# A change to a kernel

A Trainium2 kernel in raw Bass. Each change is traced through the code before it is run; then its result is given, and at the end why.

## The inputs

From the reference program:

~~~python
kernel_name = 'mk_seq_postln_d4_jaxref_r8_6eb67b'
~~~

The reference program's inputs, by name, type and shape:

~~~text
L0_attn_x: float32 [16, 256, 128]
L0_attn_Wq: float32 [128, 128]
L0_attn_bq: float32 [128]
L0_attn_Wk: float32 [128, 128]
L0_attn_bk: float32 [128]
L0_attn_Wv: float32 [128, 128]
L0_attn_bv: float32 [128]
L0_attn_Wo: float32 [128, 128]
L0_attn_bo: float32 [128]
L0_ffn_router_w: float32 [128, 8]
L0_ffn_w1: float32 [8, 128, 512]
L0_ffn_b1: float32 [8, 512]
L0_ffn_w2: float32 [8, 512, 128]
L0_ffn_b2: float32 [8, 128]
L1_attn_W: float32 [384, 128]
L1_attn_b: float32 [384]
L1_ffn_W_r: float32 [128, 128]
L1_ffn_W_k: float32 [128, 128]
L1_ffn_W_v: float32 [128, 128]
L1_ffn_mu_r: float32 [128]
L1_ffn_mu_k: float32 [128]
L2_attn_Wq: float32 [128, 128]
L2_attn_Wk: float32 [128, 128]
L2_attn_Wv: float32 [128, 128]
L2_attn_Wo: float32 [128, 128]
L2_ffn_W_r: float32 [128, 128]
L2_ffn_W_k: float32 [128, 128]
L2_ffn_W_v: float32 [128, 128]
L2_ffn_mu_r: float32 [128]
L2_ffn_mu_k: float32 [128]
L3_attn_W_q: float32 [128, 64]
L3_attn_W_k: float32 [128, 64]
L3_attn_W_v: float32 [128, 64]
L3_attn_W_o: float32 [64, 128]
L3_ffn_gate_w: float32 [16, 128]
L3_ffn_w1: float32 [16, 128, 512]
L3_ffn_w2: float32 [16, 512, 128]
~~~

## The kernel

This version passes the check below. Parts that the changes do not touch are left out, as marked.

~~~python
from contextlib import ExitStack
import numpy as np
import concourse.bass as bass
from concourse import mybir
P = 128
D = 128
SEQS = 16
S = 256
TILES = SEQS * S // P
HEADS = 16
DH = D // HEADS
SLOTS = 4
EPS = 1e-5
E0 = 8
F = 512
FC = F // P
# ... lines 17 to 35 left out
class Seq:
    def __init__(self, n, slot, least, turn):
        self.n, self.slot, self.least, self.turn = n, slot, least, turn
    def back(self, k):
        return self.n - (k if isinstance(self.n, int) else min(k, self.least))
def sweep(eng, lags, step, n=SEQS, lead=0):
    def peeled(s):
        step(lambda k: Seq(s - k, (s - k) % SLOTS, s - k, (s - k) // SLOTS) if 0 <= s - k < n else None)
    first = lags - 1 + lead
    full = n - first
    for s in range(first):
        peeled(s)
    with eng.Fori(0, full // SLOTS) as i:
        for c in range(SLOTS):
            s0 = first + c
            step(lambda k: Seq(SLOTS * i + (s0 - k), (s0 - k) % SLOTS, s0 - k,
                               i + (s0 - k) // SLOTS))
    for s in range(first + full // SLOTS * SLOTS, n + lags - 1):
        peeled(s)
# ... lines 55 to 66 left out
def wait(eng, sem, n):
    if isinstance(n, int) and n <= 0:
        return
    eng.wait_ge(sem, n)
def wait_apart(eng, sem, n, passed):
    wait(eng, sem, n)
    eng.sem_inc(passed, 1)
def post_norm_stack(nc, x, mats, cols, rows, router0, pack0,
                    w_l3, wo_l3, gate, pack3, out):
    with ExitStack() as ctx:
        def sb(name, shape, dt=F32, at=ctx):
            return at.enter_context(nc.sbuf_tensor(name, shape, dt))
        def sem(name):
            return ctx.enter_context(nc.semaphore(name))
# ... lines 81 to 163 left out
        passed = sem("passed")
# ... lines 165 to 251 left out
        def norm_apply(dve, q, done, of=None, bank=None, rows=None):
            of = of or every
            dve.wait_ge(of.ln_rs, done + q.n + 1)
            for t in range(2):
                row = of.res[q.slot][:, t:t + 1, :] if bank is None else bank[:, t * P:t * P + P].unsqueeze(1)
                to = rows[:, t:t + 1, 0:D] if rows is not None else xg[:, bass.ds(2 * q.n + t, 1), :]
                nc.vector.tensor_scalar(to, row,
                                        of.mv[q.slot][:, t, 0:1], of.rstd[q.slot][:, t, :],
                                        ALU.subtract, ALU.mult).then_inc(of.ln_x, 1)
# ... lines 261 to 264 left out
        def heads_sync(sp, a, g, n, routed):
            def step(at):
# ... lines 267 to 274 left out
                if (q := at(1)):
# ... lines 276 to 278 left out
                    wait_apart(sp, ts_ps, 16 * (a + q.back(3)), passed)
                    sp.dma_start(qs[q.slot][MAX_AT::DH, :, :].rearrange("r h k -> r (h k)"),
                                 zt[:, 0:S // 2].bitcast(BF16)).then_inc(stacked[q.slot], 16)
                    for part in range(3):
                        wait_apart(sp, parts_sb, 3 * (a + q.n) + part + 1, passed)
# ... lines 284 to 288 left out
                if routed and (q := at(6)):
                    wait_apart(sp, ln_x, 2 * (n + q.n + 1), passed)
                    wait_apart(sp, scattered[q.slot], 64 * q.turn, passed)
# ... lines 292 to 300 left out
        def heads_tensor(pe, a, g, causal, layer, routed):
# ... lines 302 to 375 left out
            def between(at, j, u):
                if (j, u) == (0, 0) and (q := at(0)):
                    wait(pe, v_sb, 2 * (a + q.back(1)))
                    wait(pe, ont_sb, a + q.back(4))
# ... lines 380 to 392 left out
                if (j, u) == (1, 1) and (q := at(3)):
# ... lines 394 to 397 left out
                    wait_apart(pe, m_parts, 4 * (a + q.n + 1), passed)
# ... lines 399 to 481 left out
        def heads_scalar(act, a, g, causal, routed):
# ... lines 483 to 490 left out
            def step(at):
                for j in range(8):
# ... lines 493 to 503 left out
                    if j == 1 and (q := at(3)):
                        act.wait_ge(mt_ps, a + q.n + 1)
                        wait(act, ts_ps, 16 * (a + q.back(1)))
# ... lines 507 to 522 left out
                    if j == 7 and (q := at(4)):
                        act.wait_ge(ont_ps, a + q.n + 1)
                        wait(act, y_ps, a + q.back(1))
                        nc.scalar.copy(ont[q.slot % 2][:, :], p0[:, 0:S]).then_inc(ont_sb, 1)
                    if routed and j == 3 and (q := at(6)):
                        act.wait_ge(xrt_ps, q.n + 1)
                        wait(act, lg_ps, q.back(1))
# ... lines 530 to 533 left out
        def heads_vector(dve, a, n, causal, layer, routed):
            def row_max(q, j):
                b, qt = j // 2, j % 2
                if j == 0:
                    wait(dve, m_parts, 4 * (a + q.back(1)))
# ... lines 539 to 544 left out
            def split_max(q):
# ... lines 546 to 548 left out
                wait(dve, mt_ps, a + q.back(1))
                nc.vector.tensor_scalar(mp[s][:, :, :, 0, :], mx[s][:, :, :, :], -1.0, None,
                                        ALU.mult).then_inc(m_parts, 1)
                dve.wait_ge(m_parts, k + 1)
                nc.vector.scalar_tensor_tensor(mr[s][:, :, :, :], mx[s][:, :, :, :], -1.0, mp[s][:, :, :, 0, :],
                                               ALU.mult, ALU.subtract).then_inc(m_parts, 1)
# ... lines 555 to 559 left out
            def step(at):
                for j in range(8):
# ... lines 562 to 565 left out
                    if j == 4 and (q := at(5)):
                        dve.wait_ge(y_ps, a + q.n + 1)
                        wait(dve, ln_x, 2 * (n + q.back(3)))
                        y = p1[:, S:2 * S].rearrange("p (t d) -> p t d", t=2)
                        if layer == 0:
                            dve.wait_ge(xb_sb, q.n + 1)
                            nc.vector.tensor_tensor(res[q.slot][:, :, :], y, xb[q.slot][:, :, :],
                                                    ALU.add).then_inc(res_sb, 1)
                        else:
                            nc.vector.tensor_tensor(res[q.slot][:, :, :], y,
                                                    xg[:, bass.ds(2 * q.n, 2), :], ALU.add).then_inc(res_sb, 1)
                    if j == 4 and (q := at(5)):
                        norm_stats(dve, q, n)
                    if j == 2 and (q := at(1)):
                        dve.wait_ge(v_ps, a + q.n + 1)
                        for t in range(2):
                            v = p0[:, t * P:t * P + P].rearrange("p (h d) -> p h d", h=HEADS)
                            dst = va[q.slot][:, t, :, 0:DH]
                            if layer == 0:
                                nc.vector.tensor_tensor(dst, v, row("bv0").rearrange("p (h d) -> p h d", h=HEADS),
                                                        ALU.add).then_inc(v_sb, 1)
                            else:
                                nc.vector.tensor_copy(dst, v).then_inc(v_sb, 1)
                    if j == 6 and (q := at(4)):
                        dve.wait_ge(ot_ps, a + q.n + 1)
                        for t, bank in ((0, p0), (1, p1)):
                            o = bank[:, :].rearrange("p (h d) -> p h d", d=32)
                            r = rc[q.slot % 2][:, t, :]
                            if layer == 2:
                                nc.vector.tensor_scalar(r.unsqueeze(2), o[:, :, DH:DH + 1], 1e-12, None,
# ... lines 596 to 598 left out
                            else:
                                nc.vector.reciprocal(r.unsqueeze(2), o[:, :, DH:DH + 1]).then_inc(o_rc2, 1)
                        for t, bank in ((0, p0), (1, p1)):
                            dve.wait_ge(o_rc2, 2 * (a + q.n) + t + 1)
                            o = bank[:, :].rearrange("p (h d) -> p h d", d=32)
                            nc.vector.tensor_tensor(on[q.slot % 2][:, t, :].rearrange("p (h d) -> p h d", h=HEADS),
                                                    o[:, :, 0:DH],
                                                    rc[q.slot % 2][:, t, :].unsqueeze(2).to_broadcast([P, HEADS, DH]),
                                                    ALU.mult).then_inc(o_nrm, 1)
                    if j == 5 and (q := at(5)):
                        norm_apply(dve, q, n)
# ... lines 610 to 618 left out
            sweep(dve, 9 if routed else 6, step, lead=SLOTS if routed else 0)
        def heads_pool(pool, a, n, layer, routed):
            for i in range(SLOTS if layer == 0 else 0):
                nc.gpsimd.memset(qs[i][:, :, :].rearrange("p h k -> p (h k)").bitcast(F32), 0.0).then_inc(stack_zero, 1)
            def step(at):
# ... lines 624 to 626 left out
                if routed and (q := at(8)):
                    wait_apart(pool, wt_sb, 5 * (q.n + 1), passed)
                    number(pool, q, 0, xr[q.slot][:, :, :, D:D + 1])
                    scatter(pool, q, 0, xr[q.slot][:, 0], xs0)
                if layer == 0 and (q := at(3)):
# ... lines 632 to 634 left out
                    wait(pool, res_sb, q.back(3))
                    for t in range(2):
                        ins = nc.gpsimd.tensor_tensor(xb[q.slot][:, t:t + 1, :], xg[:, bass.ds(2 * q.n + t, 1), :],
                                                      row("bo0").unsqueeze(1), ALU.add)
# ... lines 639 to 643 left out
            sweep(pool, 9 if routed else 6, step)
        pt0, pt1, pm0, pm1, po0, po1 = (b[:, i, :] for b in (pt, pm, po) for i in range(2))
# ... lines 646 to 658 left out
        def single_tensor(pe, g, n):
            def step(at):
                first = at(0)
                at = behind(at, 1)
                if (q := at(3)):
                    s = q.slot % 2
                    pe.wait_ge(vn_sb, 2 * (q.n + 1))
                    wait(pe, ln_x, 2 * (n + q.back(1)))
                    for i in range(2):
                        y = (po0, po1)[s][:, i * P:i * P + P]
# ... lines 669 to 675 left out
                if (q := at(1)):
                    s = q.slot % 2
                    pe.wait_ge(kq_sb, 2 * (q.n + 1))
                    wait(pe, e1_sb, 2 * q.back(1))
# ... lines 680 to 694 left out
            sweep(pe, 6, step)
        def single_scalar(act, g, n):
            def step(at):
# ... lines 698 to 700 left out
                if (q := at(2)):
# ... lines 702 to 704 left out
                    wait(act, res_sb, n + q.back(1))
                    for t in range(2):
                        nc.scalar.mul(vn[s][:, t, :], v1[s][:, t, :], inv1[s][:, t:t + 1]).then_inc(vn_sb, 1)
                if (q := at(1)):
                    s = q.slot % 2
                    act.wait_ge(s1_nb, 2 * q.n + 2)
                    wait(act, res_sb, n + q.back(1))
# ... lines 712 to 715 left out
                if (q := at(0)):
                    act.wait_ge(kq_ps, q.n + 1)
                    wait(act, s1_ps, q.back(1))
                    for i, b in enumerate(("bq1", "bk1")):
                        nc.scalar.activation(kq[q.slot % 2][:, i, :], p1[:, i * S:i * S + S], ACT.Identity,
                                             bias=col(b)).then_inc(kq_sb, 1)
            sweep(act, 6, step)
        def single_vector(dve, n):
            def step(at):
                at = behind(at, 1)
                if (q := at(2)):
                    s = q.slot % 2
# ... lines 728 to 733 stand in the diff
                    nc.vector.tensor_reduce(m1[s][:, :], (pt1, pm1)[s][:, :].rearrange("p (t k) -> p t k", t=2), AX.X,
                                            ALU.max).then_inc(s1_nb, 1)
                    dve.wait_ge(s1_nb, 2 * q.n + 1)
                    nc.vector.tensor_scalar(nb1[s][:, :], m1[s][:, :], -1.0 / D, None,
                                            ALU.mult).then_inc(s1_nb, 1)
                if (q := at(0)):
                    s = q.slot % 2
                    dve.wait_ge(v1_ps, q.n + 1)
# ... lines 742 to 749 stand in the diff
        with ExitStack() as mem:
            rs = [sb(f"rs{i}", [P, 2, D], F32, mem) for i in range(SLOTS)]
            kr = [sb(f"kr{i}", [P, S], F32, mem) for i in range(2)]
            ka = [sb(f"ka{i}", [P, S], F32, mem) for i in range(2)]
            gv = [sb(f"gv{i}", [P, 2, D], F32, mem) for i in range(2)]
        mix_w, r_ps, k_ps = sem("mix_w"), sem("r_ps"), sem("k_ps")
        r_sb, kr_sb, ka_sb, vf_ps, gv_sb = sem("r_sb"), sem("kr_sb"), sem("ka_sb"), sem("vf_ps"), sem("gv_sb")
        def mixing_weights(act):
# ... lines 758 to 765 left out
        def mixing_tensor(pe, a, g, n, layer):
# ... lines 767 to 794 left out
            sweep(pe, 4, step)
        def mixing_scalar(act, a, g, layer):
            def step(at):
                if (q := at(0)):
                    copy_xt(act, q, g)
                if (q := at(1)):
                    s = q.slot % 2
                    act.wait_ge(k_ps, a + q.n + 1)
                    wait(act, ka_sb, a + q.back(1))
                    nc.scalar.activation(kr[s][:, :], pt0[:, 0:S], ACT.Relu).then_inc(kr_sb, 1)
                    act.wait_ge(r_ps, a + q.n + 1)
                    wait(act, gv_sb, a + q.back(3))
# ... lines 807 to 809 left out
                    wait(act, vf_ps, a + q.back(1))
                    nc.scalar.activation(ka[s][:, :], kr[s][:, :], ACT.Square).then_inc(ka_sb, 1)
            sweep(act, 4, step)
        def mixing_vector(dve, a, n):
            def step(at):
                if (q := at(3)):
                    norm_apply(dve, q, n)
                if (q := at(2)):
                    s = q.slot % 2
                    dve.wait_ge(vf_ps, a + q.n + 1)
                    nc.vector.tensor_tensor(gv[s][:, :, :], pt1[:, 0:S].rearrange("p (t d) -> p t d", t=2),
                                            rs[q.slot][:, :, :], ALU.mult).then_inc(gv_sb, 1)
                    dve.wait_ge(gv_sb, a + q.n + 1)
                    nc.vector.tensor_tensor(res[q.slot][:, :, :], gv[s][:, :, :], xg[:, bass.ds(2 * q.n, 2), :],
                                            ALU.add).then_inc(res_sb, 1)
                    norm_stats(dve, q, n)
            sweep(dve, 4, step)
        def mixing_pool(pool, n):
# ... lines 828 to 830 left out
            sweep(pool, 4, step)
# ... lines 832 to 850 left out
        def linear_sync(sp, g, n):
            def step(at):
                if (q := at(0)):
                    load_x(sp, q, g, n)
                if (q := at(6)):
                    wait_apart(sp, ln_x, 2 * (n + q.n + 1), passed)
                    sp.dma_start(yd3[bass.ds(SPARE + q.n * S, S), :].rearrange("(t p) d -> p t d", p=P),
                                 rows3[q.slot][:, :, 0:D]).then_inc(rows_moved[q.slot], 16)
            sweep(sp, 7, step)
        def linear_tensor(pe, g, n, a):
            logits, ranks = pm0[:, S:S + 2 * E3], pm1[:, S:S + 2 * E3]
            def step(far):
# ... lines 863 to 866 left out
                if (q := at(2)):
# ... lines 868 to 873 left out
                    pe.matmul(po0[:, 0:LD], am[s][:, 0, :], k0, start=True, stop=True)
                    pe.matmul(po0[:, LD:2 * LD], am[s][:, 1, :], k0, start=True, stop=False)
                    pe.matmul(po0[:, LD:2 * LD], am[s][:, 2, :], k1, start=False, stop=True).then_inc(o3_ps, 1)
# ... lines 877 to 895 left out
                if (q := at(2)):
# ... lines 897 to 899 left out
                    pe.transpose(po1[:, 0:P], o3[q.slot % 2][:, :, :].rearrange("p t d -> p (t d)"),
                                 ident[:, :]).then_inc(ot3_ps, 1)
                if (q := far(5)):
# ... lines 903 to 906 left out
                    pe.transpose(po0[:, S:S + P], rows3[q.slot][:, 0, 0:D], ident[:, :])
                    pe.transpose(po0[:, S + P:2 * S], rows3[q.slot][:, 1, 0:D], ident[:, :]).then_inc(xrt_ps, 1)
# ... lines 909 to 920 left out
                if (q := at(2)):
# ... lines 922 to 925 left out
                    for t in range(2):
                        last = pe.matmul((pm1, po1)[t][:, t * P:t * P + P], ot3[q.slot % 2][t * LD:t * LD + LD, :],
# ... lines 928 to 939 left out
            sweep(pe, 8, step)
        def linear_scalar(act, g, a):
            def step(far):
# ... lines 943 to 947 left out
                if (q := at(2)):
                    act.wait_ge(ot3_ps, q.n + 1)
                    wait(act, y3_ps, q.back(1))
                    nc.scalar.copy(ot3[q.slot % 2][:, :], po1[:, 0:P]).then_inc(ot3_sb, 1)
                if (q := far(5)):
                    act.wait_ge(xrt_ps, a + q.n + 1)
                    wait(act, lg_ps, a + q.back(1))
                    nc.scalar.copy(xrt[q.slot % 2][:, :], po0[:, S:2 * S]).then_inc(xrt_sb, 1)
                if (q := at(0)):
                    s = q.slot % 2
                    act.wait_ge(t3_ps, q.n + 1)
                    wait(act, a3_ps, q.back(1))
                    nc.scalar.copy(vt3[s][LD:P, :], p1[0:LD, 0:S]).then_inc(vt3_sb, 1)
                    wait(act, el_sb, 2 * q.back(1))
# ... lines 962 to 965 left out
                    wait(act, tok_sb, q.back(1))
# ... lines 967 to 970 left out
        def linear_vector(dve, n, a):
            logits, ranks = pm0[:, S:S + 2 * E3], pm1[:, S:S + 2 * E3]
            def step(far):
# ... lines 974 to 980 left out
                if (q := at(2)):
# ... lines 982 to 984 left out
                    nc.vector.tensor_tensor(o3[s][:, :, :], po0[:, 0:2 * LD].rearrange("p (t d) -> p t d", t=2),
                                            inv3[q.slot][:, :].unsqueeze(2).to_broadcast([P, 2, LD]),
                                            ALU.mult).then_inc(o3_sb, 1)
                routing(1, 0)
                if (q := at(1)):
                    s = q.slot % 2
                    dve.wait_ge(a3_ps, q.n + 1)
                    nc.vector.tensor_tensor(am[s][:, 0:2, :], pt1[:, 0:S].rearrange("p (a b) -> p a b", a=2),
                                            upto[:, :, :], ALU.mult).then_inc(am_sb, 1)
                    nc.vector.tensor_tensor(am[s][:, 2, :], pt1[:, S:S + P], upto[:, 0, :], ALU.mult).then_inc(am_sb, 1)
                routing(2, 1)
                if (q := at(1)):
                    dve.wait_ge(z3_ps, q.n + 1)
                    nc.vector.tensor_tensor(zq[s][:, :, :], pm0[:, 0:2 * LD].rearrange("p (t d) -> p t d", t=2),
                                            tok[q.slot][:, :, 0, :], ALU.mult).then_inc(zq_sb, 1)
                routing(3, 2)
                if (q := at(1)):
                    dve.wait_ge(zq_sb, q.n + 1)
                    nc.vector.tensor_reduce(den[s][:, :], zq[s][:, :, :], AX.X, ALU.add).then_inc(den_sb, 1)
# ... lines 1004 to 1011 left out
                if (q := at(0)):
                    s = q.slot % 2
                    dve.wait_ge(el_sb, 2 * q.n + 1)
                    nc.vector.scalar_tensor_tensor(qt3[s][LD:P, :], p1[LD:P, 0:S], 0.0, elt[s][LD:P, :], ALU.max,
                                                   ALU.add).then_inc(qt3_sb, 1)
                routing(5, 5)
                if (q := at(0)):
                    dve.wait_ge(el_sb, 2 * q.n + 2)
                    nc.vector.scalar_tensor_tensor(tok[q.slot][:, :, :, :].rearrange("p a b c -> p (a b c)"),
                                                   pt0[:, 0:S], 0.0, el[s][:, :], ALU.max, ALU.add).then_inc(tok_sb, 1)
                routing(None, 6)
                if (q := at(3)):
                    wait(dve, xrt_ps, a + q.back(3))
# ... lines 1025 to 1037 left out
        def linear_pool(pool, n, a):
            def step(at):
                if (q := at(8)):
                    wait_apart(pool, place_sb, a + q.n + 1, passed)
# ... lines 1042 to 1064 left out
        def choose(dve, q, a, E, choices, bank, part):
            s, k = q.slot % 2, a + q.n
            if part == 0:
                dve.wait_ge(lg_ps, k + 1)
                nc.vector.tensor_copy(lg[s][:, :, 0:E], bank.rearrange("p (t e) -> p t e", t=2)
                                      ).then_inc(lg_sb, 1)
            elif part == 1:
                wait_apart(dve, lg_sb, k + 1, passed)
                for t in range(2):
                    nc.vector.max(top[s][:, t, :], lg[s][:, t, 0:E]).then_inc(top_sb, 1)
            elif part == 2:
                for t in range(2):
                    wait_apart(dve, top_sb, 2 * k + 1 + t, passed)
# ... lines 1078 to 1087 left out
            elif part == 5:
                dve.wait_ge(oh_sb, 4 * (k + 1))
                if choices == 2:
                    nc.vector.tensor_tensor(sel[q.slot][:, :, 0:E], oh[s][:, 0, :, 0:E], oh[s][:, 1, :, 0:E],
                                            ALU.add).then_inc(sel_sb, 1)
# ... lines 1093 to 1098 left out
        def put(dve, q, a, E, choices, base, bank, part):
            s, k = q.slot % 2, a + q.n
            sd = a // SEQS + k
            r = bank.rearrange("p (t e) -> p t e", t=2)
# ... lines 1103 to 1105 left out
            if part == 0:
                dve.wait_ge(seen_sb, sd + 1)
                dve.wait_ge(sel_sb, k + 1)
                nc.vector.tensor_tensor(run[s][:, 0:E], seen[q.slot][:, 0:E], sel[q.slot][:, 0, 0:E],
                                        ALU.add).then_inc(sel2_sb, 1)
            elif part == 1:
                dve.wait_ge(sel2_sb, k + 1)
                nc.vector.tensor_tensor(seen[(q.slot + 1) % SLOTS][:, 0:E], run[s][:, 0:E],
                                        sel[q.slot][:, 1, 0:E], ALU.add).then_inc(seen_sb, 1)
            elif choices == 2:
                e2 = sm[s][:, 0, :]
                if part == 2:
                    dve.wait_ge(rank_ps, k + 1)
                    nc.vector.tensor_tensor(rank[s][:, :, 0:E], r, base[:, :, :], ALU.add).then_inc(rank_sb, 1)
                    dve.wait_ge(eg_sb, k + 1)
                    nc.vector.tensor_tensor(gs[s][:, :, 0:E], eg[s][:, :, 0:E], oh[s][:, 1, :, 0:E],
                                            ALU.mult).then_inc(wt_sb, 1)
                elif part == 3:
                    dve.wait_ge(rank_sb, k + 1)
                    for i in range(2):
                        nc.vector.tensor_tensor(pick[s][:, i, :, 0:E], oh[s][:, i, :, 0:E], rank[s][:, :, 0:E],
                                                ALU.mult).then_inc(pick_sb, 1)
                    dve.wait_ge(wt_sb, w0 + 1)
                    nc.vector.tensor_reduce(e2, gs[s][:, :, 0:E], AX.X, ALU.add).then_inc(wt_sb, 1)
                elif part == 4:
                    dve.wait_ge(pick_sb, 2 * (k + 1))
                    nc.vector.tensor_reduce(both, pick[s][:, :, :, 0:E], AX.X, ALU.add).then_inc(pl_sb, 1)
                    dve.wait_ge(wt_sb, w0 + 2)
                    nc.vector.tensor_scalar(sm[s][:, 1, :], e2, 1.0, None, ALU.add).then_inc(wt_sb, 1)
                elif part == 5:
# ... lines 1136 to 1139 left out
                    nc.vector.reciprocal(xr[q.slot][:, 0, :, D + 1:D + 2], sm[s][:, 1, :].unsqueeze(2)).then_inc(wt_sb, 1)
                elif part == 6:
                    dve.wait_ge(wt_sb, w0 + 4)
                    nc.vector.tensor_tensor(xr[q.slot][:, 1, :, D + 1:D + 2], e2.unsqueeze(2),
                                            xr[q.slot][:, 0, :, D + 1:D + 2], ALU.mult).then_inc(wt_sb, 1)
            else:
                keep, lost, all_e, inv_e = (sm[s][:, i, :] for i in range(4))
                if part == 2:
                    dve.wait_ge(rank_ps, k + 1)
                    nc.vector.tensor_tensor(pick[s][:, 0, :, 0:E], oh[s][:, 0, :, 0:E], r,
                                            ALU.mult).then_inc(rank_sb, 1)
                    nc.vector.tensor_tensor(pick[s][:, 1, :, 0:E], oh[s][:, 0, :, 0:E], base[:, :, :],
                                            ALU.mult).then_inc(pick_sb, 1)
                    dve.wait_ge(eg_sb, k + 1)
                    nc.vector.tensor_reduce(all_e, eg[s][:, :, 0:E], AX.X, ALU.add).then_inc(wt_sb, 1)
                elif part == 3:
                    dve.wait_ge(rank_sb, k + 1)
                    dve.wait_ge(pick_sb, 2 * SEQS + q.n + 1)
                    nc.vector.tensor_reduce(both, pick[s][:, :, :, 0:E], AX.X, ALU.add).then_inc(pl_sb, 1)
                    dve.wait_ge(wt_sb, w0 + 1)
                    nc.vector.reciprocal(inv_e, all_e).then_inc(wt_sb, 1)
                elif part == 4:
                    dve.wait_ge(pl_sb, k + 1)
                    nc.vector.tensor_scalar(keep, pl[s][:, 0, :], float(CAP3), None, ALU.is_le).then_inc(wt_sb, 1)
                    nc.vector.scalar_tensor_tensor(pl[s][:, 2, :], pl[s][:, 0, :], float(CAP3), pl[s][:, 1, :],
                                                   ALU.min, ALU.add).then_inc(wt_sb, 1)
                elif part == 5:
                    dve.wait_ge(wt_sb, w0 + 4)
                    nc.vector.tensor_tensor(lost, pl[s][:, 2, :], dump[:, of_seq], ALU.subtract).then_inc(wt_sb, 1)
                    nc.vector.tensor_tensor(rows3[q.slot][:, :, D + 1:D + 2], inv_e.unsqueeze(2), keep.unsqueeze(2),
                                            ALU.mult).then_inc(wt_sb, 1)
                elif part == 6:
                    dve.wait_ge(wt_sb, w0 + 6)
                    nc.vector.tensor_tensor(pl[s][:, 3, :], lost, keep, ALU.mult).then_inc(wt_sb, 1)
                elif part == 7:
                    dve.wait_ge(wt_sb, w0 + 7)
                    wait(dve, scattered[q.slot], 64 * (SEQS // SLOTS) + 32 * q.turn)
                    nc.vector.tensor_tensor(place[q.slot][:, 0, :], pl[s][:, 3, :], dump[:, of_seq],
                                            ALU.add).then_inc(place_sb, 1)
        def count_from_zero():
            nc.vector.memset(seen[0][:, :], 0.0).then_inc(seen_sb, 1)
        def ranks_tensor(pe, q, a, E, bank):
# ... lines 1182 to 1185 left out
            pe.matmul(bank[:, 0:E], upto16[:, :], s[:, 0, 0:E], start=True, stop=False)
            pe.matmul(bank[:, 0:E], ones16[:, :], before, start=False, stop=True)
            pe.matmul(bank[:, E:2 * E], upto16[:, :], s[:, 1, 0:E], start=True, stop=False)
            pe.matmul(bank[:, E:2 * E], ones16[:, :], s[:, 0, 0:E], start=False, stop=False)
            pe.matmul(bank[:, E:2 * E], ones16[:, :], before, start=False, stop=True).then_inc(rank_ps, 1)
# ... lines 1191 to 1195 left out
        def number(pool, q, a, ids):
            nc.gpsimd.tensor_scalar(ids, ids, float(SLOTS * S), None, ALU.add).then_inc(numbered, 1)
            wait_apart(pool, numbered, a + q.n + 1, passed)
# ... lines 1199 to 1225 left out
        def list_vector(dve):
# ... lines 1227 to 1234 left out
            chain(v.tensor_scalar(count_f[:, :], p1[:, 0:E0], float(S - 1), None, ALU.add))
# ... lines 1236 to 1238 left out
            chain(v.tensor_tensor_scan(cum[:, :], ones[:, 0:E0], grp[:, :], 0.0, ALU.mult, ALU.add))
            chain(v.tensor_tensor(past[:, :, :], cum[:, :].unsqueeze(1).to_broadcast([P, NG, E0]),
                                  iota_g[:, :].unsqueeze(2).to_broadcast([P, NG, E0]), ALU.is_le))
            chain(v.tensor_reduce(g_e[:, :], past[:, :, :], AX.X, ALU.add))
            chain(v.tensor_tensor(spent[:, :, :], past[:, :, :], grp[:, :].unsqueeze(1).to_broadcast([P, NG, E0]),
                                  ALU.mult))
            chain(v.tensor_reduce(g_b[:, :], spent[:, :, :], AX.X, ALU.add))
            chain(v.tensor_tensor(g_j[:, :], iota_g[:, :], g_b[:, :], ALU.subtract))
            chain(v.tensor_scalar(g_o[:, :], g_j[:, :], float(S), None, ALU.mult))
            chain(v.scalar_tensor_tensor(g_b[:, :], g_e[:, :], float(ROOM0), g_o[:, :], ALU.mult, ALU.add))
            chain(v.tensor_copy(g_off[:, :], g_b[:, :]))
            chain(v.tensor_scalar(g_j[:, :], g_e[:, :], float(E0 - 1), None, ALU.min))
            chain(v.tensor_copy(g_exp[:, :], g_j[:, :]))
            assert done[0] == LIST
        def list_tails(eng, of):
            eng.wait_ge(list_sb, 1)
            for e in of:
                c = eng.value_load(count_i[0:1, e:e + 1], min_val=0, max_val=CAP0)
                eng.dma_start(xs0[bass.ds(c + e * ROOM0, S), :].rearrange("(p r) d -> p (r d)", p=P),
                              zt[:, 0:2 * RW]).then_inc(tails, 16)
# ... lines 1259 to 1264 stand in the diff
        he = [sb(f"he{i}", [P, FC, CAP3]) for i in range(2)]
        yt = [sb(f"yt{i}", [P, CAP3]) for i in range(2)]
        ye = [sb(f"ye{i}", [P, 4, D]) for i in range(SLOTS)]
        xet_ps, xet_sb, he_ps, he_sb, yt_ps, yt_sb, ye_ps, ye_sb = (sem(s) for s in (
            "xet_ps", "xet_sb", "he_ps", "he_sb", "yt_ps", "yt_sb", "ye_ps", "ye_sb"))
        rows_in_sb = [sem(f"rows_in_sb{i}") for i in range(SLOTS)]
        weights_in = [sem(f"weights_in{i}") for i in range(SLOTS)]
        grp_out = [sem(f"grp_out{i}") for i in range(SLOTS)]
# ... lines 1273 to 1279 stand in the diff
            packed, width = (pack0, B2_AT + 1) if first else (pack3, B1_AT)
            def load_weights(slot, e):
                sp.dma_start(we[slot][:, 0:width], packed[bass.ds(e, 1)].rearrange("e p w -> p (e w)")
                             ).then_inc(weights_in[slot], 16)
            if first:
                sp.wait_ge(list_sb, LIST)
                for i in range(EARLY):
# ... lines 1287 to 1294 left out
            sp.wait_ge(zeroed, 16 if first else 32)
            def step(at):
                if (q := at(1)) and not (isinstance(q.n, int) and q.n < (EARLY if first else SLOTS)):
                    e = sp.value_load(g_exp[0:1, bass.ds(q.n, 1)], min_val=0, max_val=E0 - 1) if first else q.n
                    wait_apart(sp, yt_sb, a + q.back(3), passed)
                    load_weights(q.slot, e)
                if (q := at(0)):
                    if first:
# ... lines 1303 to 1309 stand in the diff
                        sp.dma_start(xe[q.slot][0:T - 2 * P, 2, :], rows_in[bass.ds(r + 2 * P, T - 2 * P), :]
                                     ).then_inc(rows_in_sb[q.slot], 16)
            sweep(sp, 2, step, NG if first else E3, lead=3 if first else SLOTS)
        def experts_tensor(pe, a, T, n):
            hb = [pt0, pt1, pm0, pm1]
            def step(at):
                if (q := at(0)):
                    wait(pe, xet_sb, a + q.n)
                    pe.wait_ge(rows_in_sb[q.slot], 16 * (NG // SLOTS) + 32 * (q.turn + 1) if a else 16 * (q.turn + 1))
# ... lines 1319 to 1331 stand in the diff
                    for c in range(FC):
                        wait(pe, he_sb, 4 * (a + q.back(1)) + c + 1)
# ... lines 1334 to 1345 stand in the diff
                if (q := at(1)):
                    wait(act, yt_ps, a + q.back(1))
                    for c in range(FC):
                        act.wait_ge(he_ps, 4 * (a + q.n) + c + 1)
# ... lines 1350 to 1356 stand in the diff
            whole = [(0, 2, P)] if a == 0 else [(0, 2, P), (2, 3, CAP3 - 2 * P)]
            def step(at):
                if (q := at(0)):
                    dve.wait_ge(xet_ps, a + q.n + 1)
                    wait(dve, he_ps, 4 * (a + q.back(1)))
                    nc.vector.tensor_copy(xet[q.slot % 2][:, 0:T], p0[:, 0:T]).then_inc(xet_sb, 1)
                if (q := at(2)):
                    dve.wait_ge(yt_ps, a + q.n + 1)
                    wait(dve, ye_ps, a + q.back(1))
                    if biased:
                        nc.vector.tensor_scalar(yt[q.slot % 2][:, 0:T], po0[:, 0:T], we[q.slot][:, B2_AT:B2_AT + 1],
                                                None, ALU.add).then_inc(yt_sb, 1)
                    else:
# ... lines 1370 to 1395 stand in the diff
        def experts_pool(pool, a, T, n, rows):
            if a:
# ... lines 1398 to 1411 stand in the diff
            def step(at):
                if (q := at(0)):
                    wait_apart(sp, mixed.res_sb, q.back(3), passed)
                    for c in range(2):
                        sp.dma_start(yr[q.slot][:, :, c, :],
                                     yd0[bass.ds(SPARE + c * SEQS * S + q.n * S, S), :].rearrange("(t p) d -> p t d", p=P)
                                     ).then_inc(gathered[q.slot], 16)
                if (q := at(4)):
                    load_x(sp, q, g, "mixed")
            sweep(sp, 5, step)
        def combine_pool(pool, a, then=None):
# ... lines 1423 to 1427 left out
            sweep(pool, 12 if then else 5, step)
        def combine_vector(dve, then):
            def step(at):
                then(behind(at, 6))
                if (q := at(4)):
                    norm_apply(dve, q, 0, mixed)
                if (q := at(2)):
                    dve.wait_ge(gathered[q.slot], 32 * (q.turn + 1))
                    nc.vector.tensor_tensor(mixed.res[q.slot][:, :, :], yr[q.slot][:, :, 0, :], yr[q.slot][:, :, 1, :],
                                            ALU.add).then_inc(mixed.res_sb, 1)
                    norm_stats(dve, q, 0, mixed)
            sweep(dve, 12, step)
        def last_sync(sp, n):
            for s in grp_out:
                sp.wait_ge(s, OUTS0 + OUTS3)
            def step(at):
                if (q := at(0)):
                    wait_apart(sp, mixed.ln_x, 2 * (n + q.back(3)), passed)
# ... lines 1446 to 1448 left out
                if (q := at(4)):
                    wait_apart(sp, mixed.ln_x, 2 * (n + q.n + 1), passed)
                    sp.dma_start(out[bass.ds(2 * q.n, 2)].rearrange("t p d -> p t d"),
                                 xg[:, bass.ds(2 * q.n, 2), :]).then_inc(out_done, 16)
            sweep(sp, 5, step)
            sp.wait_ge(out_done, 16 * SEQS)
        def last_vector(dve, n, got):
            def step(at):
                if (q := at(0)):
                    wait_apart(dve, gathered[q.slot], got // SLOTS + 16 * (q.turn + 1), passed)
                    norm_stats(dve, q, n, mixed, loaded=True)
                if (q := at(2)):
                    norm_apply(dve, q, n, mixed)
            sweep(dve, 3, step)
# ... lines 1463 to 1466 left out
        def _(sp):
# ... lines 1468 to 1471 left out
            sp.dma_start(xs0[E0 * ROOM0:E0 * ROOM0 + 8 * S, :].rearrange("(e p r) d -> p e (r d)", p=P, e=8),
                         zt[:, 0:2 * RW].unsqueeze(1).to_broadcast([P, 8, 2 * RW])).then_inc(zeroed, 16)
            list_tails(sp, range(E0 // 2))
            experts_sync(sp, 0, True)
            sp.dma_start(xs3[0:E3 * CAP3, :].rearrange("n d -> (n d)").rearrange("(e p k) -> p e k", p=P, e=E3),
                         zt[:, :].unsqueeze(1).to_broadcast([P, E3, CAP3 * RW // P])).then_inc(zeroed, 16)
# ... lines 1478 to 1485 left out
        def _(pe):
# ... lines 1487 to 1489 left out
            pe.matmul(po0[:, 0:3 * D], ones[0:1, :], row1[:, :], start=True, stop=True)
            by_half(po1[:, 0:2], ident[:, :], cv[:, 0:2]).then_inc(rows_ps, 1)
# ... lines 1492 to 1524 left out
        def _(dve):
# ... lines 1526 to 1530 left out
            nc.vector.tensor_scalar(minus_id[:, :], ident16[:, :], -1.0, None, ALU.mult).then_inc(consts_v, 1)
            nc.vector.tensor_reduce(max_row[:, :], ident[:, :].rearrange("p (g r) -> p g r", g=2)[:, :, MAX_AT:MAX_AT + 3 * DH:DH],
                                    AX.XY, ALU.add).then_inc(consts_v, 1)
            dve.wait_ge(consts_v, CONSTS_V - SLOTS - 4)
            nc.vector.tensor_scalar(max_row[:, :], max_row[:, :], float(np.uint32(0x3F803F80).view(np.float32)), None,
                                    ALU.mult).then_inc(consts_v, 1)
            dve.wait_ge(consts_v, CONSTS_V - SLOTS - 3)
            for i in range(SLOTS):
                nc.vector.tensor_copy(ks[i][:, :, :].rearrange("p h k -> p (h k)").bitcast(F32),
                                      max_row[:, :].to_broadcast([P, HP * S // 2])).then_inc(consts_v, 1)
            dve.wait_ge(w_in, W_IN)
            for name in ("q0", "q2"):
                nc.vector.tensor_scalar(mat(name), mat(name), float(DH) ** -0.5, None, ALU.mult).then_inc(consts_v, 1)
            nc.vector.tensor_scalar(omu[:, :], cv[:, COLS.index("mr1"):COLS.index("mr1") + 4], -1.0, 1.0,
                                    ALU.mult, ALU.add).then_inc(consts_v, 1)
            dve.wait_ge(rows_ps, 1)
            for i in range(len(ROWS)):
                nc.vector.tensor_copy(rowb[:, i, :], po0[:, i * D:i * D + D]).then_inc(rows_sb, 1)
            nc.vector.tensor_scalar(bias[:, 0:1], po1[:, 0:1], float(DH) ** -0.5, None, ALU.mult).then_inc(rows_sb, 1)
            nc.vector.tensor_copy(bias[:, 1:2], po1[:, 1:2]).then_inc(rows_sb, 1)
# ... lines 1551 to 1667 left out
~~~

## The check

Each version is built for the chip and then run in the instruction-level simulator with its race detector on. The run must end, and the outputs must be finite and agree with the reference within bounds. A version can fail by a data race, a semaphore race, a deadlock, NaN or inf, wrong values, a read of memory that it has not written, or a refusal by the build. The simulator fills memory that was never written with NaN and refuses most reads of bytes that still belong to an earlier tile.

## Change 1, to the kernel above

~~~diff
--- before.py
+++ after.py
@@ -728,6 +728,8 @@
                     dve.wait_ge(e1_sb, 2 * (q.n + 1))
                     wait(dve, vn_sb, 2 * q.back(1))
                     nc.vector.reciprocal(inv1[s][:, :], sum1[s][:, :]).then_inc(inv1_sb, 1)
+                if (q := at(4)):
+                    norm_apply(dve, q, n, bank=(po0, po1)[q.slot % 2])
                 if (q := at(1)):
                     s = q.slot % 2
                     dve.wait_ge(s1_ps, q.n + 1)
@@ -742,8 +744,6 @@
                     wait(dve, vn_sb, 2 * (q.back(1)))
                     nc.vector.tensor_tensor(v1[s][:, :, :], pt0[:, 0:S].rearrange("p (t d) -> p t d", t=2),
                                             row("bv1").unsqueeze(1).to_broadcast([P, 2, D]), ALU.add).then_inc(v1_sb, 1)
-                if (q := at(4)):
-                    norm_apply(dve, q, n, bank=(po0, po1)[q.slot % 2])
                 if (q := at(3)):
                     norm_stats(dve, q, n, bank=(po0, po1)[q.slot % 2])
             return step
@@ -1259,6 +1259,8 @@
         W2_AT, B1_AT, B2_AT = F, F + FC * D, F + FC * D + FC
         we = [sb(f"we{i}", [P, B2_AT + 1]) for i in range(SLOTS)]
         xe = [sb(f"xe{i}", [P, 4, RW]) for i in range(SLOTS)]
+        xh = [sb(f"xh{i}", [P, 3, D]) for i in range(2)]
+        w_row = [sb(f"w_row{i}", [P, 3, 1]) for i in range(SLOTS)]
         to_row = [sb(f"to_row{i}", [P, 4], U32) for i in range(SLOTS)]
         to_row_sb = sem("to_row_sb")
         xet = [sb(f"xet{i}", [P, CAP3]) for i in range(2)]
@@ -1273,7 +1275,7 @@
         EARLY = 3
         def pieces(T):
             return [(i, min(P, T - i * P)) for i in range(-(-T // P))]
-        scaled_sb = sem("scaled_sb")
+        w_row_sb = sem("w_row_sb")
         def experts_sync(sp, a, first):
             T = S if first else CAP3
             rows_in = xs0 if first else xs3
@@ -1303,7 +1305,7 @@
                         r = sp.value_load(g_off[0:1, bass.ds(q.n, 1)], min_val=0, max_val=E0 * ROOM0 + 7 * S)
                     else:
                         r = q.n * CAP3
-                    wait_apart(sp, ye_sb, a + q.back(3), passed)
+                    wait_apart(sp, to_row_sb, a + q.back(3), passed)
                     sp.dma_start(xe[q.slot][:, 0:2, :], rows_in[bass.ds(r, 2 * P), :].rearrange("(t p) d -> p t d", p=P)
                                  ).then_inc(rows_in_sb[q.slot], 16)
                     if not first:
@@ -1319,13 +1321,6 @@
                     for i, m in pieces(T):
                         last = pe.transpose(p0[:, i * P:i * P + m], xe[q.slot][0:m, i, 0:D], ident[0:m, 0:m])
                     last.then_inc(xet_ps, 1)
-                if (q := at(2)):
-                    wait(pe, yt_sb, a + q.n)
-                    pe.wait_ge(he_sb, 4 * (a + q.n + 1))
-                    for c in range(FC):
-                        last = pe.matmul(po0[:, 0:T], we[q.slot][:, W2_AT + c * D:W2_AT + c * D + D],
-                                         he[q.slot % 2][:, c, 0:T], start=(c == 0), stop=(c == FC - 1))
-                    last.then_inc(yt_ps, 1)
                 if (q := at(1)):
                     pe.wait_ge(xet_sb, a + q.n + 1)
                     pe.wait_ge(weights_in[q.slot], 16 * (a // SLOTS + q.turn + 1))
@@ -1334,12 +1329,19 @@
                         pe.matmul(hb[c][:, 0:T], we[q.slot][:, c * P:c * P + P], xet[q.slot % 2][:, 0:T],
                                   start=True, stop=True).then_inc(he_ps, 1)
                 if (q := at(2)):
+                    wait(pe, yt_sb, a + q.n)
+                    pe.wait_ge(he_sb, 4 * (a + q.n + 1))
+                    for c in range(FC):
+                        last = pe.matmul(po0[:, 0:T], we[q.slot][:, W2_AT + c * D:W2_AT + c * D + D],
+                                         he[q.slot % 2][:, c, 0:T], start=(c == 0), stop=(c == FC - 1))
+                    last.then_inc(yt_ps, 1)
+                if (q := at(3)):
                     pe.wait_ge(yt_sb, a + q.n + 1)
                     wait(pe, ye_sb, a + q.n)
                     for i, m in pieces(T):
                         last = pe.transpose(po1[0:m, i * D:i * D + D], yt[q.slot % 2][:, i * P:i * P + m], ident[:, :])
                     last.then_inc(ye_ps, 1)
-            sweep(pe, 3, step, n, lead=0 if a else 1)
+            sweep(pe, 4, step, n, lead=0 if a else 1)
         def experts_scalar(act, a, T, n, biased):
             hb = [pt0, pt1, pm0, pm1]
             def step(at):
@@ -1350,7 +1352,7 @@
                         nc.scalar.activation(he[q.slot % 2][:, c, 0:T], hb[c][:, 0:T], ACT.Gelu_apprx_tanh,
                                              bias=we[q.slot][:, B1_AT + c:B1_AT + c + 1] if biased else zero_col[:, :]
                                              ).then_inc(he_sb, 1)
-            sweep(act, 3, step, n)
+            sweep(act, 4, step, n)
         def experts_vector(dve, a, T, n, biased):
             k = len(pieces(T))
             outs = 0 if a == 0 else OUTS0
@@ -1370,26 +1372,25 @@
                         nc.vector.tensor_copy(yt[q.slot % 2][:, 0:T], po0[:, 0:T]).then_inc(yt_sb, 1)
                     wait(dve, grp_out[q.slot], outs + 16 * k * q.turn)
                     for i, j, m in whole:
+                        nc.vector.tensor_copy(w_row[q.slot][0:m, i:j, :], xe[q.slot][0:m, i:j, D + 1:D + 2]
+                                              ).then_inc(w_row_sb, 1)
+                        wait(dve, ye_sb, a + q.back(1))
+                        nc.vector.tensor_scalar(xh[q.slot % 2][0:m, i:j, :], xe[q.slot][0:m, i:j, 0:D],
+                                                0.5 if biased else 1.0, None, ALU.mult).then_inc(w_row_sb, 1)
                         last = nc.vector.tensor_tensor(to_row[q.slot][0:m, i:j].unsqueeze(2), xe[q.slot][0:m, i:j, D:D + 1],
                                                        spare[0:m, q.slot, i:j].unsqueeze(2), ALU.max)
                     last.then_inc(to_row_sb, 1)
+                if (q := at(3)):
                     dve.wait_ge(ye_ps, a + q.n + 1)
                     wait(dve, grp_out[q.slot], outs + 16 * k * q.turn)
-                    if biased:
-                        nc.vector.tensor_tensor(ye[q.slot][:, 0:2, :], po1[:, 0:2 * D].rearrange("p (t d) -> p t d", d=D),
-                                                xe[q.slot][:, 0:2, D + 1:D + 2].to_broadcast([P, 2, D]),
-                                                ALU.mult).then_inc(scaled_sb, 1)
-                        dve.wait_ge(scaled_sb, q.n + 1)
-                        last = nc.vector.scalar_tensor_tensor(ye[q.slot][:, 0:2, :], xe[q.slot][:, 0:2, 0:D], 0.5,
-                                                              ye[q.slot][:, 0:2, :], ALU.mult, ALU.add)
-                    else:
-                        for i, m in pieces(T):
-                            last = nc.vector.scalar_tensor_tensor(ye[q.slot][0:m, i:i + 1, :],
-                                                                  po1[0:m, i * D:i * D + D].unsqueeze(1),
-                                                                  xe[q.slot][0:m, i, D + 1:D + 2],
-                                                                  xe[q.slot][0:m, i:i + 1, 0:D], ALU.mult, ALU.add)
+                    dve.wait_ge(w_row_sb, 2 * (a + len(whole) * (q.n + 1)))
+                    for i, m in pieces(T):
+                        last = nc.vector.scalar_tensor_tensor(ye[q.slot][0:m, i:i + 1, :],
+                                                              po1[0:m, i * D:i * D + D].unsqueeze(1),
+                                                              w_row[q.slot][0:m, i, :],
+                                                              xh[q.slot % 2][0:m, i:i + 1, :], ALU.mult, ALU.add)
                     last.then_inc(ye_sb, 1)
-            sweep(dve, 3, step, n, lead=0 if a else SLOTS)
+            sweep(dve, 4, step, n, lead=0 if a else SLOTS)
         gathered = [sem(f"gathered{i}") for i in range(SLOTS)]
         OUTS0 = 16 * 2 * NG // SLOTS
         OUTS3 = 16 * 3 * E3 // SLOTS
@@ -1398,14 +1399,14 @@
                 for s in rows_moved:
                     pool.wait_ge(s, 48 * (SEQS // SLOTS))
             def step(at):
-                if (q := at(2)):
+                if (q := at(3)):
                     pool.wait_ge(to_row_sb, a + q.n + 1)
                     wait_apart(pool, ye_sb, a + q.n + 1, passed)
                     for i, m in pieces(T):
                         pool.indirect_dma_start(
                             out=rows, out_offset=bass.IndirectOffsetOnAxis(ap=to_row[q.slot][0:m, i:i + 1], axis=0),
                             in_=ye[q.slot][0:m, i, :], in_offset=None).then_inc(grp_out[q.slot], 16)
-            sweep(pool, 3, step, n, lead=0 if a else SLOTS)
+            sweep(pool, 4, step, n, lead=0 if a else SLOTS)
         def combine_sync(sp, g):
             for s in grp_out:
                 sp.wait_ge(s, OUTS0)
~~~

### Trace

1. Hunks in order.
- `single_vector`: `norm_apply` at(4) moves ahead of the at(1) and at(0) blocks. It touches po0/po1, `ln_rs`, `ln_x`, `xg`.
- Allocation: new `xh` (2 × [P,3,D]) and `w_row` (4 × [P,3,1]). `scaled_sb` becomes `w_row_sb`.
- `experts_sync`: the xe reload waits `to_row_sb` instead of `ye_sb`.
- `experts_tensor`: the W2 matmul moves after the W1 matmul, the yt transpose goes from at(2) to at(3), lags become 4, lead is kept.
- `experts_scalar`: lags 4.
- `experts_vector`: stage 2 gains the w_row copy and the scaled xh. `ye` moves to at(3) and is one fused form for both phases.
- `experts_pool`: the scatter is at(3), lags 4.

2. `norm_apply` move. DVE uses `behind(at, 1)`. Taking it as one step later, at step s at(2)=s-3, at(4)=s-5, at(1)=s-2, at(0)=s-1. The apply waits `ln_rs` for group s-5, whose stats ran last in DVE step s-1. Could the producer of `ln_rs` stand behind something DVE now issues later? The printed ACT blocks at(2), at(1), at(0) follow lines 698 to 700, which are left out. If the rstd work is there, it precedes that step's needs for `s1_nb`. Steps before it need only earlier DVE steps. The hidden lines decide fully, but nothing printed forms a cycle.

3. Bank use after that move. The PE writes y of group g into `(po0, po1)[s]` after `wait(pe, ln_x, 2 * (n + q.back(1)))`, that is, after the apply of g-2, same bank. That wait does not depend on the apply's place in the step. An earlier apply still follows its own stats in queue order and reads mv and rstd after `ln_rs`. It writes the same xg rows as before.

4. `w_row_sb` count. Phase one: `whole` has one entry, two increments per group. The wait is `2 * (0 + 1*(n+1))`: group 0 gives 2, group 20 gives 42, group NG-1 gives 2·NG. Phase two: a is the number of groups already run (the same base `xet_sb` and `ye_sb` use), `whole` has two entries, four increments each. The wait is 2a + 4(n+1): group 0 gives 2a+4. Stage 2 of n+1 runs before stage 3 of n, so the count may already be higher, but all increments come from one FIFO engine. The count cannot be met without group n's pair: in-order increments reach the value exactly at group n's last copy.

5. RAW on DVE. The Trainium skill's Vector engine page says a same-engine read after write is not safe on queue order alone. `ye` reads `w_row` as a pointer scalar and `xh` as in1; the new wait `dve.wait_ge(w_row_sb, ...)` stands right before it, so both are complete.

6. WAR on `xh`, two slots. Group n overwrites n-2. `wait(dve, ye_sb, a + q.back(1))` is n-1, reached once ye of groups 0 to n-2 are done. Groups 0 and 1 wait -1 and 0, skipped in phase one. Group 6 waits 5, so group 4 is done. Phase two group 0 waits a-1, which covers the last even group when NG is a multiple of 4, as `NG // SLOTS` in the counts implies.

7. WAR on `w_row`, four slots. Its copy precedes the `ye_sb` wait of its own group. The previous group's wait was n-2, covering group n-3, hence n-4. The `grp_out` wait above also covers the scatter of n-4, which followed its ye. At the start of phase two that `grp_out` wait, counted from `outs`, covers slots 0 to 3 likewise.

8. xe reload. `to_row_sb >= a + n - 3` means group n-4's to_row finished. Remaining xe readers are the PE transpose, the w_row copy, the xh scale and to_row. The first is behind `xet_ps`, waited by DVE earlier; the other three are on DVE in FIFO order with to_row last. `ye` no longer reads xe. In phase two with `whole` of two entries, only the final to_row increments, after both pieces. Group 0 waits a-3, covering group a-4 in slot 0.

9. Other buffers. `to_row` for n+4 is rewritten after `wait(dve, grp_out[q.slot], outs + 16*k*q.turn)`, kept in stage 2. That wait is repeated in stage 3 before `ye`. `yt` of n overwrites n-2 after `wait(dve, ye_ps, a + q.back(1))`. po1: the transpose of n waits `ye_sb >= a+n`, so ye n-1 has read it. po0: `wait(pe, yt_sb, a + q.n)` travels with the block. `he` of n follows `yt_ps` of n-2. The W2 weights and bias in `we` are released by `yt_sb`, incremented by the very instruction that reads the bias. None of these lost its wait in the move.

10. Deadlock by steps. PE step s: at(0)=s needs xet_sb of s-1 (DVE step s-1). at(1)=s-1 needs xet_sb s-1 and he_sb of s-2, whose ACT work needs yt_ps of s-4, issued in PE step s-2. at(2)=s-2 needs yt_sb of s-3 (DVE step s-1). at(3)=s-3 needs that yt_sb and ye_sb of s-4 (DVE step s-1). DVE step s: at(0) needs xet_ps s and he_ps through s-2; at(2)=s-2 needs yt_ps s-2 and ye_ps s-4, grp_out of s-6 and ye_sb of s-4; at(3)=s-3 needs ye_ps s-3, PE step s. Pool step s scatters s-3 after DVE step s. SP loading group s needs to_row of s-4, DVE step s-2. Every edge points to an earlier step or earlier in the same step.

11. Sweep ends. DVE phase one: first = 3+4 = 7, so in the loop at(3) starts at group 4, turn 1. PE: first = 4, at(3) starts at group 1, so no zero count reaches a register wait. ACT: first = 3, at(1) starts at 2, back(1) is 1. The peeled tail runs to n+2, so at(3) reaches n-1 everywhere, pool included.

12. Values and written bytes. Before, phase one: y·w + 0.5·x; now xh = 0.5·x, then po1·w + xh. Phase two scales by 1.0. `pieces(T)` for T=256 gives i = 0, 1, both covered by (0,2,P). For CAP3 the third piece has CAP3-2P rows, covered by (2,3,CAP3-2P) in w_row and xh alike. xe rows are loaded before `yt_ps` can fire, through `rows_in_sb`.

13. Legality and space. `scalar_tensor_tensor` takes one PSUM tensor, one SBUF tensor and a [m,1] SBUF scalar, all starting at partition 0: at most one PSUM input. `xh` adds 2·3·128·4 = 3072 bytes and `w_row` 48 before padding. The total cannot be formed from the printed lines. They may overlie freed tensors such as `rs`, yet the four `we` of 4116 bytes already exceed the 10240 bytes of those printed. Lines 832 to 850 are hidden.

14. Weighing. No fault was found. The riskiest new access is the earlier xe reload, closed by `last.then_inc(to_row_sb, 1)` coming after both copies out of xe. Next is the two-slot xh, closed by the `ye_sb` wait. Space and the unseen `ln_rs` producer remain as residual risk. The forecast is a pass.

Verdict before the run: it passes the check (chance of passing: 85 in 100).

### Result

The version passed the check.

## Why change 1 passed

A near version failed with a data race:

~~~text
RaceCondition: Single-core race (core 0)
WRITE(xh0) without proper synchronization with prior op READ(xh0) which is DVE instruction #985, but this WRITE is only synchronized with DVE instructions through #981.
Prior Instruction I-16945 : DVE TensorScalarPtr wait:S[w_row_sb]>=2 out=[dt.float32@ye0_set:[[512, 128], [1, 128]]] in=[dt.float32@po_set+512:[[1024, 128], [1, 128]], dt.float32@w_row0_set:[[3, 128], [1, 1]], dt.float32@xh0_set:[[384, 128], [1, 128]]] op0=AluOpType.mult reverse0=False op1=AluOpType.add reverse1=False apply_transpose=False is_tensor_scalar_addr=False is_scalar_tensor_tensor=True is_tensor_tensor_scan=False negate_second_output=False 
[cut]
~~~

From that version to this one:

~~~diff
--- before.py
+++ after.py
@@ -1375,4 +1375,5 @@
                         nc.vector.tensor_copy(w_row[q.slot][0:m, i:j, :], xe[q.slot][0:m, i:j, D + 1:D + 2]
                                               ).then_inc(w_row_sb, 1)
+                        wait(dve, ye_sb, a + q.back(1))
                         nc.vector.tensor_scalar(xh[q.slot % 2][0:m, i:j, :], xe[q.slot][0:m, i:j, 0:D],
                                                 0.5 if biased else 1.0, None, ALU.mult).then_inc(w_row_sb, 1)
~~~

The easiest place to break was `xh`: two buffers for a value written in stage 2 and read in stage 3. Group n writes `xh[q.slot % 2]`, last read by group n-2's `ye` instructions, one step earlier on the same engine. Queue order alone does not order that pair for the checker. The line that does is `wait(dve, ye_sb, a + q.back(1))`: group 2 waits for `ye_sb` >= 1, which the last `ye` piece of group 0 raises, after the piece with i = 0.

The near version lacks only this line. Its message names `READ(xh0)`, DVE #985, with `wait:S[w_row_sb]>=2` and output `ye0`: group 0's first `ye` piece. The later WRITE was synchronized only through #981. The message is cut before it prints the writer; by the code, the next write of `xh[0]` after that read is group 2's `tensor_scalar`.

The rule, that reusing a buffer needs an observed completion even when both accesses run on the Vector engine, is what the message enforces. The Vector engine page measures only the read-after-write case, which `dve.wait_ge(w_row_sb, ...)` covers here. Whether the missing wait would corrupt data on the chip is not run.

The trace in hindsight. The forecast was right. Step 6 decided it: it derives the two-slot reuse and closes it with the `ye_sb` wait, exactly the line that the near version lacks. Its counts recompute: group 6 waits for 5, so groups 0 to 4 are done. Step 4's first count, 2, appears in the message as `w_row_sb>=2`. Step 2 rests on left-out lines, both the body of `behind` and the producer of `ln_rs`; step 13 could form no space total. The pass settles both doubts for the build and the simulator. Step 14 ranked the `xe` reload above `xh`, although the near version's fault lay in `xh`.

To carry over. When a fused step is split into two pipeline stages with a double-buffered temporary between them, check both directions: the wait before the read, and a wait before the overwrite that shows the reader of two groups earlier is complete, even when both run on the Vector engine.
